# A change to a kernel

A Trainium2 kernel in raw Bass. Each change is traced through the code before it is run; then its result is given, and at the end why.

## The inputs

From the reference program:

~~~python
kernel_name = 'mk_gnn_resnorm_d4_gnn_r32_c984d5'
~~~

The reference program's inputs, by name, type and shape:

~~~text
x: float32 [3125, 32]
src: int32 [100000]
dst: int32 [100000]
edge_type_86: int32 [100000]
L0_gnn_weight: float32 [16, 32, 32]
L0_gnn_w_comp: float32 [86, 16]
L0_gnn_self_loop_weight: float32 [32, 32]
L0_gnn_A1_w: float32 [32, 32]
L0_gnn_A1_b: float32 [32]
L0_gnn_A2_w: float32 [32, 32]
L0_gnn_A2_b: float32 [32]
L0_gnn_rel_emb: float32 [86, 32]
L2_gnn_attn_w: float32 [64]
~~~

## The kernel

This version passes the check below. Parts that the changes do not touch are left out, as marked.

~~~python
from contextlib import ExitStack
from math import sqrt
import concourse.bass as bass
from concourse import mybir
F32, I32 = mybir.dt.float32, mybir.dt.int32
I8, BF16, F16, FP8, U8 = mybir.dt.int8, mybir.dt.bfloat16, mybir.dt.float16, mybir.dt.float8e4, mybir.dt.uint8
ALU, ACT, AX = mybir.AluOpType, mybir.ActivationFunctionType, mybir.AxisListType
P = 128
NODES, FEAT = 3125, 32
BLOCKS = -(-NODES // P)
NODES_PAD = BLOCKS * P
EDGES = 100000
TILES = -(-EDGES // P)
# ... lines 14 to 24 left out
SLOTS = 4
GROUPS = -(-TILES // SLOTS)
WINDOW = SLOTS * P
GROUPED = GROUPS * WINDOW
# ... lines 29 to 34 left out
DUO = 2
DUOS = GROUPS // DUO
WIDE = DUO * SLOTS
LINE = 4
LINES = GROUPS // LINE
LINE_DUOS = LINE // DUO
LINE_BUFS = 3
BATCH = 4
BATCHES = GROUPS // BATCH
BATCH_DUOS = BATCH // DUO
AHEAD = 11
SIDES = 14
PAGES = 5
DELAY = 2
ROW_PAGES = 6
STORE_DELAY = SIDES + 10
LINE_ROWS = 98
LINE_GROUPS = GROUPS // LINE_ROWS
# ... lines 53 to 79 stand in the diff
FIRST_SIDES = FIRST_STORED * P // PAGE - 1
MIXES = BASES + 1
# ... lines 82 to 84 left out
assert QUARTERS * PER_QUARTER == BASES
# ... lines 86 to 88 left out
PROJ = 2 * FEAT + SCORED
PROJ_AT, PROJ_PER_BANK = 100, 5
assert LINES * LINE == GROUPS == BATCHES * BATCH and PAIRS <= BANK and LINE_ROWS * LINE_GROUPS == GROUPS
assert DUOS * DUO == GROUPS and LINE_DUOS * DUO == LINE and BATCH_DUOS * DUO == BATCH == LINE and PICKED[-1] < DUOS
ADJ_COLS = BLOCKS * P
# ... lines 94 to 118 left out
class Chain:
    def __init__(self, eng, sem):
        self.eng, self.sem, self.count, self.loops = eng, sem, 0, []
    def value(self):
        total = self.count
        for var, per_turn, _, _ in self.loops:
            total = var * per_turn + total
        return total
    def link(self, instruction):
        self.step(instruction)
        self.wait()
# ... lines 130 to 136 left out
    def leave(self):
        _, per_turn, turns, start = self.loops.pop()
        assert self.count - start == per_turn, (self.count - start, per_turn)
        self.count = start + turns * per_turn
class Carver:
    def __init__(self, whole, words):
        self.whole, self.words, self.at = whole, words, 0
    def cut(self, cols, dt=F32, n=P, n0=0):
        size = {F32: 4, I32: 4, BF16: 2, F16: 2, FP8: 1, U8: 1}[dt]
        words = -(-cols * size // 4)
        ap = self.whole[n0:n0 + n, self.at:self.at + words]
        self.at += words
        assert self.at <= self.words, (self.at, self.words)
        return (ap if dt == F32 else ap.bitcast(dt))[:, 0:cols]
def gnn(nc, x_pad, edges, src_cols, pick_rows, dst_cols, next_cols, bases, dst_rows_in, rel_rows_in, a1_rows, a2_rows, rel_emb_cols,
         weight, w_comp, w_comp_t, self_loop, a1_t, a2_t, rel_emb, attn_w, out):
    ctx = ExitStack()
    with ctx:
        def sb(name, shape, dt=F32):
            return ctx.enter_context(nc.sbuf_tensor(name, shape, dt))
        def sem(name):
            return ctx.enter_context(nc.semaphore(name))
        feat_table = nc.dram_tensor("feat_table", [NODES_PAD, ROW], F32, kind="Internal").ap()
        dst_table = nc.dram_tensor("dst_table", [NODES_PAD, FEAT], F32, kind="Internal").ap()
# ... lines 161 to 167 stand in the diff
        dst_rows = sb("dst_rows", [P, BLOCKS, FEAT])
        agg = sb("agg", [P, BLOCKS, FEAT + 1])
        work = sb("work", [P, BLOCKS, FEAT])
        stat = sb("stat", [P, 4, BLOCKS])
        src_norm = sb("src_norm", [P, BLOCKS])
        dst_norm = sb("dst_norm", [P, BLOCKS])
        aggT = sb("aggT", [P, NODES_PAD])
        a12 = sb("a12", [FEAT + 1, PROJ])
        a1_n = sb("a1_n", [FEAT, SCORED])
        a2_n = sb("a2_n", [FEAT, SCORED])
        rel_emb_t = sb("rel_emb_t", [FEAT, RELS])
        sl = sb("sl", [FEAT, FEAT])
        attn = sb("attn", [P, 2 * FEAT])
        mix = sb("mix", [P, MIX_COLS, FEAT])
        rel_side = sb("rel_side", [RELS, REL_COLS])
        ident = sb("ident", [P, P])
        ones = sb("ones", [P, P])
        eps = sb("eps", [P, 1])
        spare = sb("spare", [P, 1])
        pair_no = sb("pair_no", [P, HOTS * BLOCKS], F16)
# ... lines 188 to 194 stand in the diff
        ADJ_WORDS = -(-BLOCKS * ADJ_COLS // 4)
        adj_words = sb("adj_words", [P, ADJ_WORDS])
        adj = adj_words[:, :].bitcast(FP8)[:, 0:BLOCKS * ADJ_COLS].rearrange("p (b n) -> p b n", b=BLOCKS)
        adj_bytes = adj_words[:, :].bitcast(U8)[:, 0:BLOCKS * ADJ_COLS].rearrange("p (b n) -> p b n", b=BLOCKS)
        old = Carver(adj_words, ADJ_WORDS)
# ... lines 200 to 202 left out
        lastT = old.cut(NODES_PAD, n=FEAT)
# ... lines 204 to 206 left out
        last_no, last_src = old.cut(BLOCKS, I32), old.cut(BLOCKS, I32)
        zeros = old.cut(BANK)
# ... lines 209 to 230 stand in the diff
        prep.at = stay.at
# ... lines 232 to 237 stand in the diff
        row_of = bad_words.bitcast(I32).rearrange("p (g k) -> p g k", k=SLOTS)
        carried = prep.cut(GROUPS)
        rel_line, dst_line = [prep.cut(LINE_GROUPS * WINDOW, I32, n=LINE_ROWS) for _ in range(2)]
        line_parts = prep.cut(2 * LINE_GROUPS * WINDOW, BF16, n=LINE_ROWS).rearrange("p (j e) -> p j e", j=2)
        q_whole, q_rest = [prep.cut(BLOCKS * SCORED).rearrange("p (b c) -> p b c", b=BLOCKS) for _ in range(2)]
        rel_parts = prep.cut(3 * REL_COLS, BF16, n=RELS).rearrange("p (j c) -> p j c", j=3)
        rel_rest = prep.cut(REL_COLS, n=RELS)
# ... lines 245 to 250 stand in the diff
        lines = sweep.cut(LINE_BUFS * LINE * WINDOW, BF16, n=SIDE).rearrange("p (h e) -> p h e", h=LINE_BUFS)
        score, weight_e = [sweep.cut(2 * WIDE).rearrange("p (h k) -> p h k", h=2) for _ in range(2)]
        dst_hot = sweep.cut(2 * LINE * SLOTS * HOTS, BF16).rearrange("p (h k d) -> p h k d", h=2, d=HOTS)
# ... lines 254 to 258 left out
        picked = sweep.cut(WIDE * PICK_WIDE * FEAT)
# ... lines 260 to 265 left out
        nothing = sweep.cut(DUO * PAGE * MIX_COLS, BF16, n=1)
        square_sums = sweep.cut(GROUPS)
        COUNTS, FETCHED, MIXED, PICK_AT_BANK, SMALL = [bank * BANK for bank in (0, 2, 4, 6, 7)]
        MOVED = MIXED + BANK + BANK - FEAT
        dense = Carver(arena, ARENA)
        dense.at = GROUPS * SLOTS + GROUPS + 1
        parts = dense.cut(2 * BLOCKS * (PARTS + 1), F16).rearrange("p (s b c) -> p s b c", s=2, b=BLOCKS)
        restart = dense.cut(BLOCKS * FEAT).rearrange("p (b f) -> p b f", b=BLOCKS)
        keep, unscale, last_keep = dense.cut(BLOCKS), dense.cut(BLOCKS), dense.cut(BLOCKS)
        s_src, s_dst, least, level, top = [dense.cut(BLOCKS) for _ in range(5)]
# ... lines 276 to 278 left out
        score_row = dense.cut(NODES_PAD)
        scaled = dense.cut(2 * BLOCKS * SOFT).rearrange("p (e b c) -> p e b c", e=2, b=BLOCKS)
        soft_parts = dense.cut(BLOCKS * 4 * SOFT, F16).rearrange("p (b h e c) -> p b h e c", b=BLOCKS, h=2, e=2)
        NODE_WORDS = NODES_PAD // 4
# ... lines 283 to 292 left out
        kept.at = ARENA - NODES // 4 - 1 - (PIECES + 1) * BLOCKS
# ... lines 294 to 302 left out
        ps = ctx.enter_context(nc.psum_tensor("ps", [P, 8 * BANK], F32))
# ... lines 304 to 310 left out
        def proj_blocks(n, first, last):
            banks = ps[:, n * BANK:n * BANK + PROJ_PER_BANK * PROJ_AT].rearrange("p (b c) -> p b c", c=PROJ_AT)
            return banks[:, :, first:last]
# ... lines 314 to 332 left out
        parts_split, first_parts_stored, parts_stored = sem("parts_split"), sem("first_parts_stored"), sem("parts_stored")
        rows_made, rows_stored = sem("rows_made"), sem("rows_stored")
        bad_counted, bad_summed = sem("bad_counted"), sem("bad_summed")
        flag_ready = sem("flag_ready")
        gathered = [sem(f"gathered_{u}") for u in range(AHEAD)]
# ... lines 338 to 345 stand in the diff
        squared, counts_out, counts_copied = sem("squared"), sem("counts_out"), sem("counts_copied")
        score_ready, weight_ready = sem("score_ready"), sem("weight_ready")
# ... lines 348 to 382 left out
        lastT_out, lastT_ready, current_out = sem("lastT_out"), sem("lastT_ready"), sem("current_out")
        root_in, root_out = sem("root_in"), sem("root_out")
# ... lines 385 to 391 stand in the diff
        TABLES = {P_REL: 2, P_SUM: 3, P_MAX: 5, P_SOFT: 6, P_OUTDEG: 6, P_PROP: 7}
# ... lines 393 to 401 left out
        def load_lines(eng, c):
            of, h = slice(c * LINE * WINDOW, (c + 1) * LINE * WINDOW), c % LINE_BUFS
            eng.dma_start(lines[0:RELS, h, :], line_table[0:1, of].to_broadcast([RELS, LINE * WINDOW]))\
               .then_inc(line_in[h], 16)
            eng.dma_start(lines[RELS:SIDE, h, :], line_table[1:2, of].to_broadcast([PAGE, LINE * WINDOW]))\
# ... lines 407 to 409 left out
        def _(sp):
            sp.dma_start(src_t, src_cols).then_inc(src_loaded, 16)
            for to, of in ((dst_t, dst_cols.rearrange("p (g k) -> p g k", k=SLOTS)),
                           (next_t, next_cols.rearrange("p (g k) -> p g k", k=SLOTS)), (base_t, bases),
                           (dst_line, dst_rows_in), (rel_line, rel_rows_in)):
                sp.dma_start(to, of).then_inc(edges_loaded, 16)
            loads = [(a12[:, 0:FEAT], a1_t), (a12[:, FEAT:2 * FEAT], a2_t),
# ... lines 417 to 419 left out
                     (attn[:], attn_w.to_broadcast([P, 2 * FEAT]))]
# ... lines 421 to 425 left out
            assert len(loads) == LOADS
            for dst, src in loads:
                sp.dma_start(dst, src).then_inc(inputs_loaded, 16)
# ... lines 429 to 436 stand in the diff
            sp.wait_ge(parts_split, 1)
            by_block = dst_parts.rearrange("(b p) (j c) -> p b j c", p=P, j=3)
# ... lines 439 to 444 stand in the diff
                    base = sp.value_load(base_t[0:1, g:g + 1], min_val=0, max_val=NODES_PAD - PAGE)
# ... lines 446 to 448 left out
                    sp.dma_start(agg_table[bass.ds(base, PAGE), :], agg_rows[n * PAGE:(n + 1) * PAGE, c % ROW_PAGES, :])\
# ... lines 450 to 460 stand in the diff
                        sp.wait_ge(parts_stored, 16)
                    base = sp.value_load(base_t[0:1, g:g + 1], min_val=0, max_val=NODES_PAD - PAGE)
                    sp.dma_start(side[RELS:SIDE, g % SIDES].rearrange("d j c -> d (j c)"),
                                 dst_parts[bass.ds(base, PAGE), :]).then_inc(side_in[g % SIDES], 16)
# ... lines 465 to 470 left out
                for g in range(GROUPS - STORE_DELAY, GROUPS):
                    store_rows(g)
                sp.wait_ge(rows_paged, 16 * GROUPS)
                sp.dma_start(agg[:, EARLY:BLOCKS - 1, 0:FEAT],
                             agg_table[EARLY * P:(BLOCKS - 1) * P, :].rearrange("(b p) f -> p b f", p=P)).then_inc(agg_loaded, 16)
                last = rows_of(BLOCKS - 1)
                sp.dma_start(agg[0:last, BLOCKS - 1, 0:FEAT], agg_table[(BLOCKS - 1) * P:NODES, :]).then_inc(agg_loaded, 16)
            def run_dense():
                by_block = out.rearrange("(b p) f -> p b f", p=P)
                for nth, (b0, b1) in enumerate(((0, EARLY), (EARLY, BLOCKS))):
# ... lines 481 to 483 left out
            def run_general():
                sp.dma_start(feat_table.rearrange("(b p) c -> p b c", p=P), rows[:]).then_inc(rows_stored, 16)
                for to, of in ((rel_rows[:, 0:FEAT], rel_emb), (wc, w_comp_t), (wb, weight)):
                    sp.dma_start(to, of).then_inc(embedding_in, 16)
# ... lines 488 to 511 left out
        def _(pool):
            def numbers(to, pattern, base, step):
                pool.iota(to, pattern=pattern, base=base, channel_multiplier=step,
                          allow_small_or_imprecise_dtypes=True).then_inc(constants_made, 1)
            numbers(pair_no[:], [[1, HOTS * BLOCKS]], 0, 0)
# ... lines 517 to 523 stand in the diff
                               pattern=[[-1, P]], channel_multiplier=1).then_inc(constants_made, 1)
            def gather(to, table, index, done):
# ... lines 526 to 537 left out
            def run_sweep():
                for d in range(AHEAD, DUOS):
# ... lines 540 to 582 left out
        def _(pe):
            pe.wait_ge(x_loaded, 16)
            pe.wait_ge(constants_made, CONSTANTS)
# ... lines 586 to 605 left out
            def run_sweep():
                pe.wait_ge(sweep_cleared, 1)
                def fetch(d):
# ... lines 609 to 613 left out
                    for k in range(WIDE):
                        g = d * DUO + k // SLOTS
                        if k % SLOTS == 0:
                            pe.wait_ge(side_in[g % SIDES], 16 * (g // SIDES + 1))
# ... lines 618 to 623 left out
                def count(g):
                    k0 = g % DUO * SLOTS
                    if k0 == 0:
                        pe.wait_ge(pairs_ready, g // DUO + 1)
# ... lines 628 to 644 left out
                def clear_mixed(at):
                    n = DUO * PAGE * MIX_COLS
                    nc.tensor.matmul(ps[:, at:at + n], nothing[:, 0:P], nothing[:, 0:n], start=True, stop=False)
                def mix_product(at, r, first, width, rows_of_slot, factors, last):
                    m0, m1 = r * PER_QUARTER, (r + 1) * PER_QUARTER if r < QUARTERS - 1 else MIXES
                    to = ps[r * FEAT:(r + 1) * FEAT, at + first * MIX_COLS:at + (first + width) * MIX_COLS]
                    return nc.tensor.matmul(to.rearrange("p (d m) -> p d m", m=MIX_COLS)[:, :, 0:m1 - m0], rows_of_slot,
                                            factors[:, :, m0:m1], start=False, stop=last, tile_position=(0, r * FEAT))
                def sum_mixed(d):
                    pe.wait_ge(mixed_ready, d + 1)
                    at, h, u = MIXED + d % 2 * BANK, d % 2, d % AHEAD
                    for k in range(WIDE):
                        first = k // SLOTS * PAGE + STARTS[k % SLOTS]
                        width = HOTS if k == SLOTS - 1 else WIDTH
# ... lines 659 to 661 left out
                    if d + 1 < DUOS:
                        if d >= 1:
                            pe.wait_ge(sumsT_copied, d)
                        if d % BATCH_DUOS == 0 and d >= BATCH_DUOS:
                            pe.wait_ge(moved_copied, d // BATCH_DUOS)
# ... lines 667 to 671 left out
                def times_bases(c):
                    pe.wait_ge(sumsT_copied, (c + 1) * BATCH_DUOS)
                    for m in range(MIX_COLS):
# ... lines 675 to 689 stand in the diff
                                                  stop=(j == PICK_DEEP - 1 and t == 1 and k % SLOTS == SLOTS - 1))
                    mm.then_inc(pick_used, 1)
                clear_mixed(MIXED)
                fetch(0)
                for g in range(DUO):
                    count(g)
                for d in range(DUOS):
                    if d + 1 < DUOS:
                        fetch(d + 1)
                        for g in range((d + 1) * DUO, (d + 2) * DUO):
                            count(g)
# ... lines 701 to 707 stand in the diff
                nc.tensor.matmul(ps[:, SMALL:SMALL + 1], ones[:], flag_parts[:, 0:1], start=True, stop=True)\
                  .then_inc(flags_summed, 1)
            def run_dense():
# ... lines 711 to 714 left out
                def first_propagation():
                    last_block = BLOCKS - 1
                    def first_products(j, first, last):
                        for b in range(first, last):
# ... lines 719 to 731 left out
                def neighbour_sum(before, half, cols):
                    parts_before = before - SETS + len(halves)
                    for n in range(SETS):
# ... lines 735 to 738 left out
                        for first, last in spans:
# ... lines 740 to 856 left out
        def _(act):
# ... lines 858 to 865 left out
            for nth, c in enumerate(range(0, NODES_PAD, BANK)):
                w = min(BANK, NODES_PAD - c)
                act.wait_ge(xT_out, nth + 1)
                a.copy(xT[0:FEAT, c:c + w], ps[0:FEAT, c:c + w]).then_inc(xT_ready, 1)
            for n in range(BLOCKS // PROJ_PER_BANK):
                act.wait_ge(projected, n + 1)
                last = a.copy(q_whole[:, n * PROJ_PER_BANK:(n + 1) * PROJ_PER_BANK, :], proj_blocks(n, 2 * FEAT, PROJ))
            last.then_inc(q_made, 1)
            for n in range(BLOCKS // PROJ_PER_BANK):
                own = slice(n * PROJ_PER_BANK, (n + 1) * PROJ_PER_BANK)
# ... lines 876 to 886 stand in the diff
                    act.wait_ge(counts_out, g + 1)
                    at = COUNTS + g % 2 * BANK
                    a.activation(squares, ps[:, at:at + PAIRS], ACT.Square, saturate=False,
                                 accum_out=square_sums[:, g:g + 1])\
                     .then_inc(squared, 1)
                    if g >= PAGES:
                        act.wait_ge(pages_moved, g - PAGES + 1)
                    a.activation(pages[:, g % PAGES], ps[:, at:at + PAIRS].rearrange("p (d b) -> p b d", d=PAGE), ACT.Copy,
                                 saturate=False).then_inc(counts_copied, 1)
                    act.wait_ge(squared, g + 1)
                def copy_sums(d):
                    act.wait_ge(mixed_used, d + 1)
                    c, n = d // BATCH_DUOS, d % BATCH_DUOS
# ... lines 900 to 902 left out
                    a.copy(sumsT[:, c % 2, :, n * DUO * PAGE:(n + 1) * DUO * PAGE],
                           ps[:, at:at + DUO * PAGE * MIX_COLS].rearrange("p (d m) -> p m d", m=MIX_COLS))\
                     .then_inc(sumsT_copied, 1)
                def copy_moved(c):
                    act.wait_ge(moved_out, c + 1)
                    if c >= ROW_PAGES:
                        act.wait_ge(rows_paged, 16 * BATCH * (c - ROW_PAGES + 1))
                    a.copy(agg_rows[:, c % ROW_PAGES, :], ps[0:BATCH * PAGE, MOVED:MOVED + FEAT]).then_inc(moved_copied, 1)
                def move_page(g):
                    base = act.value_load(base_t[0:1, g:g + 1], min_val=0, max_val=NODES_PAD - PAGE)
                    act.wait_ge(counts_copied, g + 1)
                    if g >= 1:
                        act.wait_ge(pages_moved, g)
                    a.activation(adj_bytes[:, :, bass.ds(base, PAGE)], page_bytes[:, g % PAGES], ACT.Copy)\
                     .then_inc(pages_moved, 1)
                PIECES_FROM = [-(-(final_after(PIECE * (e + 1)) + 1) // DUO) for e in range(PIECES)]
                assert all(at + BLOCKS <= until for at, until in zip(PIECES_FROM, PIECES_FROM[1:] + [DUOS]))
                def count_piece(n):
# ... lines 921 to 924 left out
                        act.wait_ge(pieces_out, n)
# ... lines 926 to 933 stand in the diff
                    if d >= 1:
                        copy_sums(d - 1)
                    c = d // LINE_DUOS
# ... lines 937 to 951 stand in the diff
                def root(nth, b0=0, b1=BLOCKS):
                    act.wait_ge(d_root_in, nth)
                    a.activation(stat[:, 2, b0:b1], stat[:, 1, b0:b1], ACT.Sqrt, bias=eps[:], scale=1.0 / FEAT)\
                     .then_inc(d_root_out, 1)
                def out_degrees(first, last):
                    for b in range(first, last):
# ... lines 958 to 970 left out
                def copy_score_row(first, last):
                    for c in range(first, last):
# ... lines 973 to 1030 left out
        def _(dve):
# ... lines 1032 to 1069 left out
            link(v.tensor_tensor(carried, dst_t[:, :, SLOTS - 1], next_base, ALU.is_equal))
            last_off = dst_off[:, :, SLOTS - 1]
            link(v.scalar_tensor_tensor(out=bad[:, :, SLOTS - 1], in0=last_off, scalar=float(WIDTH), in1=carried,
                                        op0=ALU.is_ge, op1=ALU.is_gt))
            for k in range(SLOTS - 1):
                link(v.tensor_scalar(bad[:, :, k], dst_off[:, :, k], float(PAIR_DSTS[k]), None, ALU.is_ge))
            link(v.scalar_tensor_tensor(out=bad, in0=dst_t, scalar=float(NODES), in1=bad, op0=ALU.is_lt, op1=ALU.mult))
            link(v.tensor_reduce(flag_parts[:, 1:2], bad, AX.XY, ALU.max))
            link(v.tensor_scalar(bad, dst_off, 0.0, None, ALU.is_lt))
            link(v.tensor_reduce(flag_parts[:, 2:3], bad, AX.XY, ALU.max))
            link(v.tensor_tensor(bad, dst_t, next_t, ALU.is_gt))
            link(v.tensor_reduce(flag_parts[:, 3:4], bad, AX.XY, ALU.max))
            link(v.tensor_tensor(bad[:, :, 0], dst_t[:, :, SLOTS - 2], next_base, ALU.is_equal))
            link(v.tensor_reduce(flag_parts[:, 4:5], bad[:, 0:GROUPS - 1, 0], AX.X, ALU.max))
            link(v.tensor_tensor(bad[:, :, 0], next_base, own_base, ALU.subtract))
            link(v.tensor_scalar(bad[:, :, 1], bad[:, :, 0], float(PAGE), None, ALU.is_gt))
            link(v.tensor_reduce(flag_parts[:, 5:6], bad[:, 0:GROUPS - 1, 1], AX.X, ALU.max))
            link(v.tensor_scalar(flag_parts[:, 6:7], base_t[:, 0:1], 0.0, None, ALU.is_gt))
            link(v.tensor_scalar(flag_parts[:, 7:8], base_t[:, GROUPS - 1:GROUPS], float(NODES - PAGE), None, ALU.is_lt))
# ... lines 1089 to 1095 left out
            link(v.scalar_tensor_tensor(out=last_off, in0=carried, scalar=0.0, in1=last_off,
                                        op0=ALU.is_equal, op1=ALU.mult))
            link(v.scalar_tensor_tensor(out=last_off, in0=carried, scalar=float(WIDTH), in1=last_off,
                                        op0=ALU.mult, op1=ALU.add))
            by_slot = src_t.rearrange("p (g k) -> p g k", k=SLOTS)
            dve.wait_ge(src_loaded, 16)
# ... lines 1102 to 1111 stand in the diff
            link(v.tensor_scalar(next_no[:], hot_no[:], 1.0, None, ALU.add))
            dve.wait_ge(pick_loaded, 16)
# ... lines 1114 to 1116 left out
            link(v.tensor_tensor(pick_codes, pick_high, pick_line, ALU.add))
            dve.sem_inc(codes_made, 1)
            link(v.tensor_scalar(pick_of, block_of, PICK_WIDE - 1, None, ALU.bitwise_and))
            for first, every, at in PICK_SETS:
                own = pick_of.rearrange("p g k -> p (g k)")
                own = own[:, PICKED[first] * WIDE:].rearrange("p (d k) -> p d k", k=WIDE)[:, ::at]
                for w in range(PICK_WIDE):
                    link(v.tensor_scalar(pick_mask[:, first::every, :, w], own, float(w), 1.0 / PICK_SCALE,
                                         ALU.is_equal, ALU.mult))
            dve.wait_ge(x_loaded, 16)
            link(v.memset(x_parts[:, :, BLOCKS:PICK_DEEP * PICK_WIDE, :], 0.0))
# ... lines 1128 to 1135 left out
            link(v.tensor_copy(side[0:RELS], rel_parts.unsqueeze(1).to_broadcast([RELS, SIDES, 3, REL_COLS])))
# ... lines 1137 to 1150 left out
            def run_sweep():
                chain = Chain(dve, sweep_steps)
# ... lines 1153 to 1158 stand in the diff
                    h = c % LINE_BUFS
                    dve.wait_ge(line_in[h], 32 * (c // LINE_BUFS + 1))
                    own = lines[:, h, :]
                    v.tensor_scalar(own, own, side_no[0:SIDE, 1:2], None, ALU.is_equal).then_inc(lines_ready, 1)
# ... lines 1163 to 1169 stand in the diff
                def make_rows(d):
                    n = [P, WIDE, P // 2, 2]
                    v.tensor_tensor(row_hot[:, d % 2].rearrange("p k (v i) -> p k v i", i=2),
                                    row_no[:].rearrange("p (v i) -> p v i", i=2).unsqueeze(1).to_broadcast(n),
                                    slots_of(row_twice, d).rearrange("p g k i -> p (g k) i").unsqueeze(2).to_broadcast(n),
                                    ALU.is_equal)
                def make_pairs(d, k0, k1):
                    if k0 == 0 and d >= 2:
                        dve.wait_ge(pairs_used, (d - 1) * DUO)
                    for k in range(k0, k1):
                        n = PAIR_DSTS[k % SLOTS] * BLOCKS
                        last = v.tensor_scalar(pair_hot[:, d % 2, k, 0:n], pair_no[:, 0:n],
                                               pair_of[:, d * DUO + k // SLOTS, k % SLOTS:k % SLOTS + 1], None, ALU.is_equal)
                    if k1 == WIDE:
                        last.then_inc(pairs_ready, 1)
# ... lines 1185 to 1197 left out
                def make_last(d):
# ... lines 1199 to 1201 left out
                    v.tensor_tensor(mixed[:, d % 2, :, :, BASES], next_no[:].unsqueeze(1).to_broadcast(n),
                                    slots_of(last_off_1, d).rearrange("p g k -> p (g k)").unsqueeze(2).to_broadcast(n),
                                    ALU.is_equal)
                def weigh(d):
                    at = d % LINE_DUOS * WIDE
                    dve.wait_ge(weight_ready, d + 1)
                    step(v.scalar_tensor_tensor(out=weighted,
                                                in0=weight_e[:, d % 2, :].unsqueeze(2).to_broadcast([P, WIDE, HOTS]), scalar=0.0,
                                                in1=dst_hot[:, d // LINE_DUOS % 2, at:at + WIDE, :], op0=ALU.max, op1=ALU.mult))
                def make_mixed(d):
                    chain.wait()
                    n = [P, WIDE, HOTS, BASES]
# ... lines 1214 to 1229 stand in the diff
                    dve.wait_ge(pick_used, PICK_DEEP * (c + 1))
                    n = [P, WIDE * PICK_WIDE, FEAT]
                    step(v.tensor_tensor(picked.rearrange("p (w f) -> p w f", f=FEAT),
                                         ps[:, PICK_AT_BANK:PICK_AT_BANK + WIDE * PICK_WIDE * FEAT]
                                         .rearrange("p (w f) -> p w f", f=FEAT),
                                         pick_mask[:, c].rearrange("p k w -> p (k w)").unsqueeze(2).to_broadcast(n), ALU.mult))
                def add_halves():
                    half = PICK_WIDE // 2
                    chain.wait()
                    dve.sem_inc(pick_read, 1)
                    step(v.tensor_tensor(picked_of[:, :, 0:half], picked_of[:, :, 0:half], picked_of[:, :, half:PICK_WIDE], ALU.add))
# ... lines 1241 to 1244 left out
                make_dst_hot(0)
                make_rows(0)
# ... lines 1247 to 1253 stand in the diff
                        make_pairs(d + 1, 0, 3)
                    scores_of(d)
# ... lines 1256 to 1264 left out
                        make_pairs(d + 1, 6, WIDE)
                    if picked_now is not None:
# ... lines 1267 to 1278 stand in the diff
                dve.wait_ge(pages_moved, GROUPS)
                link(v.tensor_reduce(flag_parts[:, 1:2], square_sums, AX.X, ALU.max))
# ... lines 1281 to 1285 left out
            def run_dense():
# ... lines 1287 to 1293 left out
                def over(per_node, b0, b1, cols=FEAT):
                    return per_node[:, b0:b1].unsqueeze(2).to_broadcast([P, b1 - b0, cols])
                def centered(b0, b1):
                    own = x[:, b0:b1, :]
                    link(v.tensor_reduce(stat[:, 0, b0:b1], own, AX.X, ALU.add))
                    link(v.scalar_tensor_tensor(out=own, in0=over(stat[:, 0, :], b0, b1), scalar=-1.0 / FEAT, in1=own,
                                                op0=ALU.mult, op1=ALU.add))
                    link(v.tensor_tensor(work[:, b0:b1, :], own, own, ALU.mult))
# ... lines 1302 to 1321 left out
                def first_norm(nth, b0, b1):
                    own = x[:, b0:b1, :]
# ... lines 1324 to 1433 left out
                def soft_start(half):
                    b0, b1 = halves[half]
                    own, new = total[:, b0:b1, :], work[:, b0:b1, :]
# ... lines 1437 to 1690 left out
    after = np.full((GROUPED,), NOWHERE, np.int32)
# ... lines 1692 to 1720 left out
~~~

## The check

Each version is built for the chip and then run in the instruction-level simulator with its race detector on. The run must end, and the outputs must be finite and agree with the reference within bounds. A version can fail by a data race, a semaphore race, a deadlock, NaN or inf, wrong values, a read of memory that it has not written, or a refusal by the build. The simulator fills memory that was never written with NaN and refuses most reads of bytes that still belong to an earlier tile.

## Change 1, to the kernel above

~~~diff
--- before.py
+++ after.py
@@ -53,27 +53,28 @@
 NOWHERE = NODES_PAD - 1
 PICK_WIDE = 4
 PICK_DEEP = -(-BLOCKS // PICK_WIDE)
-PICK_RING = 4
 PICK_SCALE = 128.0
 PICK_LIMIT = 500.0
-PICK_UNITS = ((2, 2, 2, 1), (3, 2, 2))
+PICK_UNITS = ((3, 2, 2),)
 def pick_plan():
     starts, units, picked, at = [], {}, [], 1
-    while at + len(PICK_UNITS[len(picked) % 2]) + 1 < DUOS:
+    while at + len(PICK_UNITS[len(picked) % len(PICK_UNITS)]) + 1 < DUOS:
         c, deep = len(picked), 0
-        for d, n in enumerate(PICK_UNITS[c % 2]):
+        for d, n in enumerate(PICK_UNITS[c % len(PICK_UNITS)]):
             units[at + d] = [(c, j) for j in range(deep, deep + n)]
             deep += n
         assert deep == PICK_DEEP
         starts.append(at)
-        at += len(PICK_UNITS[c % 2])
+        at += len(PICK_UNITS[c % len(PICK_UNITS)])
         picked.append(at + 1)
     return starts, units, picked
 PICK_STARTS, UNITS_AT, PICKED = pick_plan()
 PICKS = len(PICKED)
 PICK_READ_AT = {d - 1: c for c, d in enumerate(PICKED)}
-CODES_AT = {c if c < 2 else DUO * PICK_STARTS[c - 1] + SIDES: c for c in range(PICKS)}
-assert len(CODES_AT) == PICKS
+PICK_BATCHES = [units for _, units in sorted(UNITS_AT.items())]
+PICK_PLACES = len(PICK_UNITS[0])
+CODES_AT = {n if n < PICK_PLACES else DUO * (d - 1) + SIDES: n for n, d in enumerate(sorted(UNITS_AT))}
+assert len(CODES_AT) == len(PICK_BATCHES) and len(set(PICK_UNITS)) == 1
 PICK_TURN = sum(len(units) for units in PICK_UNITS)
 PICK_SETS = [(n, len(PICK_UNITS), PICK_TURN) for n in range(len(PICK_UNITS))]
 FIRST_STORED = 5
@@ -161,7 +162,7 @@
         dst_parts = nc.dram_tensor("dst_parts", [NODES_PAD, 3 * REL_COLS], BF16, kind="Internal").ap()
         agg_table = nc.dram_tensor("agg_table", [NODES_PAD, FEAT], F32, kind="Internal").ap()
         line_table = nc.dram_tensor("line_table", [2, GROUPED], BF16, kind="Internal").ap()
-        pick_table = nc.dram_tensor("pick_table", [PICKS, DUO * WINDOW], F16, kind="Internal").ap()
+        pick_table = nc.dram_tensor("pick_table", [PICKS, PICK_DEEP, DUO * WINDOW], F16, kind="Internal").ap()
         rel_table = nc.dram_tensor("rel_table", [RELS, REL_ROW], F32, kind="Internal").ap()
         x = sb("x", [P, BLOCKS, FEAT])
         rows = sb("rows", [P, BLOCKS, ROW])
@@ -188,7 +189,7 @@
         row_no = sb("row_no", [P, P], BF16)
         hot_no = sb("hot_no", [P, HOTS], BF16)
         next_no = sb("next_no", [P, HOTS], BF16)
-        pick_no = sb("pick_no", [P, PICK_DEEP])
+        pick_no, pick_from = sb("pick_no", [P, 1]), sb("pick_from", [P, PICK_DEEP])
         side_no = sb("side_no", [P, 2])
         flags = sb("flags", [1, 2], I32)
         flag_parts = sb("flag_parts", [P, 10])
@@ -209,22 +210,24 @@
         edge, src_row, dst_row = old.cut(EDGE_COLS, I32), old.cut(ROW), old.cut(FEAT)
         score_g, edge_no, val = old.cut(4), old.cut(1), old.cut(FEAT + 1)
         start_g = old.cut(BLOCKS * FEAT).rearrange("p (b f) -> p b f", b=BLOCKS)
-        ARENA = 23880
+        ARENA = 23872
         arena = sb("arena", [P, ARENA])
         stay = Carver(arena, ARENA)
         src_t = stay.cut(GROUPS * SLOTS, I32)
         base_t = stay.cut(GROUPS + 1, I32)
-        pair_of, dst_off, last_off_1 = [stay.cut(GROUPS * SLOTS).rearrange("p (g k) -> p g k", k=SLOTS) for _ in range(3)]
+        pair_of = stay.cut(GROUPS * SLOTS).rearrange("p (g k) -> p g k", k=SLOTS)
+        own_off, last_off_1 = [stay.cut(GROUPS * SLOTS, BF16).rearrange("p (g k) -> p g k", k=SLOTS) for _ in range(2)]
         row_twice = stay.cut(2 * GROUPS * SLOTS, BF16).rearrange("p (g k i) -> p g k i", k=SLOTS, i=2)
         xp = stay.cut(AHEAD * WIDE * SCORED).rearrange("p (u k c) -> p u k c", u=AHEAD, k=WIDE)
         side = stay.cut(SIDES * 3 * REL_COLS, BF16, n=SIDE).rearrange("p (u j c) -> p u j c", u=SIDES, j=3)
-        codes = stay.cut(2 * DUO * WINDOW, F16).rearrange("p (h e) -> p h e", h=2)
+        first_hot = stay.cut(PICK_UNITS[0][0] * DUO * WINDOW, F16)
         pick_mask = stay.cut(PICKS * WIDE * PICK_WIDE, F16).rearrange("p (c k w) -> p c k w", c=PICKS, k=WIDE)
         pick = Carver(aggT, NODES_PAD)
         pick.at = NODES_PAD - 2 * PICK_DEEP * PICK_WIDE * FEAT // 2
         x_parts = pick.cut(2 * PICK_DEEP * PICK_WIDE * FEAT, F16).rearrange("p (t b f) -> p t b f", t=2, f=FEAT)
         pick.at = 0
-        pick_hot = pick.cut(PICK_RING * DUO * WINDOW, F16).rearrange("p (j e) -> p j e", j=PICK_RING)
+        pick_hot = [first_hot] + [pick.cut(n * DUO * WINDOW, F16) for n in PICK_UNITS[0][1:]]
+        assert pick.at <= NODES_PAD - 2 * PICK_DEEP * PICK_WIDE * FEAT // 2
         q_parts = aggT[:, 0:BLOCKS * 3 * REL_COLS // 2 + 1].bitcast(BF16)[:, 0:BLOCKS * 3 * REL_COLS]\
             .rearrange("p (b j c) -> p b j c", b=BLOCKS, j=3)
         prep = Carver(arena, ARENA)
@@ -232,6 +235,7 @@
         xT = prep.cut(NODES_PAD, n=FEAT + 1)
         dst_words, next_words = prep.cut(GROUPS * SLOTS), prep.cut(GROUPS * SLOTS)
         dst_t, next_t = [of.bitcast(I32).rearrange("p (g k) -> p g k", k=SLOTS) for of in (dst_words, next_words)]
+        dst_off, not_last = [prep.cut(GROUPS * SLOTS).rearrange("p (g k) -> p g k", k=SLOTS) for _ in range(2)]
         block_of = prep.cut(GROUPS * SLOTS, I32).rearrange("p (g k) -> p g k", k=SLOTS)
         bad_words = prep.cut(GROUPS * SLOTS)
         bad = bad_words.rearrange("p (g k) -> p g k", k=SLOTS)
@@ -245,6 +249,7 @@
         norm_parts = prep.cut(2 * FEAT + 4, n=1)
         pick_line, pick_high = rel_line[0:PICKS, :], dst_line[0:PICKS, :]
         pick_codes = line_parts[0:PICKS, 0, :].bitcast(F16)
+        shifted = Carver(adj_words, ADJ_WORDS).cut(PICK_DEEP * DUO * WINDOW, F16, n=PICKS).rearrange("p (j e) -> p j e", j=PICK_DEEP)
         pick_of = row_of
         sweep = Carver(arena, ARENA)
         sweep.at = stay.at
@@ -338,8 +343,9 @@
         line_in = [sem(f"line_in_{h}") for h in range(LINE_BUFS)]
         side_in = [sem(f"side_in_{u}") for u in range(SIDES)]
         side_made = sem("side_made")
-        pick_loaded, codes_made, codes_stored = sem("pick_loaded"), sem("codes_made"), sem("codes_stored")
-        code_in = [sem(f"code_in_{h}") for h in range(2)]
+        pick_loaded, codes_made, codes_shifted, codes_stored = [sem(of) for of in
+                                                                ("pick_loaded", "codes_made", "codes_shifted", "codes_stored")]
+        code_in = [sem(f"code_in_{h}") for h in range(PICK_PLACES)]
         pick_hots, pick_used, pick_read = sem("pick_hots"), sem("pick_used"), sem("pick_read")
         lines_ready, fetched = sem("lines_ready"), sem("fetched")
         pairs_ready, pairs_used = sem("pairs_ready"), sem("pairs_used")
@@ -385,7 +391,7 @@
         result_ready, stored = sem("result_ready"), sem("stored")
         LOADS = 13
         EDGE_LOADS = 5
-        CONSTANTS = 7
+        CONSTANTS = 8
         serial = {p: p * TILES for p in range(6)}
         summed = [p for p in range(6) if p != P_MAX]
         nth_sum = {p: n + 1 for n, p in enumerate(summed)}
@@ -429,8 +435,6 @@
             sp.wait_ge(lines_made, 1)
             sp.dma_start(line_table.rearrange("j (p e) -> p j e", p=LINE_ROWS), line_parts).then_inc(lines_stored, 16)
             sp.dma_start(pick_line, pick_rows).then_inc(pick_loaded, 16)
-            sp.wait_ge(codes_made, 1)
-            sp.dma_start(pick_table, pick_codes).then_inc(codes_stored, 16)
             sp.wait_ge(lines_stored, 16)
             sp.wait_ge(projected, BLOCKS // PROJ_PER_BANK)
             load_lines(sp, 0)
@@ -439,6 +443,8 @@
             sp.dma_start(by_block[:, 0:FIRST_STORED], q_parts[:, 0:FIRST_STORED]).then_inc(first_parts_stored, 16)
             def run_sweep():
                 sp.wait_ge(first_parts_stored, 16)
+                sp.wait_ge(codes_shifted, 1)
+                sp.dma_start(pick_table, shifted).then_inc(codes_stored, 16)
                 sp.wait_ge(codes_stored, 16)
                 def store_rows(g):
                     c, n = g // BATCH, g % BATCH
@@ -450,11 +456,14 @@
                       .then_inc(rows_paged, 16)
                 for g in range(GROUPS):
                     if g in CODES_AT:
-                        c = CODES_AT[g]
-                        if c >= 2:
-                            sp.wait_ge(pick_hots, (c - 1) * PICK_DEEP)
-                        sp.dma_start(codes[:, c % 2, :], pick_table[c:c + 1, :].to_broadcast([P, DUO * WINDOW]))\
-                          .then_inc(code_in[c % 2], 16)
+                        n = CODES_AT[g]
+                        (c, j), deep, place = PICK_BATCHES[n][0], len(PICK_BATCHES[n]), n % PICK_PLACES
+                        if n == 1:
+                            sp.wait_ge(parts_stored, 16)
+                        if n >= PICK_PLACES:
+                            sp.wait_ge(pick_used, j + deep + PICK_DEEP * (c - 1))
+                        sp.dma_start(pick_hot[place], pick_table[c:c + 1, j:j + deep, :].rearrange("c j e -> c (j e)")
+                                     .to_broadcast([P, deep * DUO * WINDOW])).then_inc(code_in[place], 16)
                     if g >= SIDES:
                         sp.wait_ge(fetched, (g - SIDES) // DUO + 1)
                     if g == FIRST_SIDES:
@@ -517,7 +526,8 @@
             numbers(row_no[:], [[1, P]], 0, 0)
             numbers(hot_no[:], [[1, HOTS]], 0, 0)
             numbers(side_no[:, 0:1], [[1, 1]], 0, 1)
-            numbers(pick_no[:], [[P, PICK_DEEP]], 0, 1)
+            numbers(pick_no[:], [[1, 1]], 0, 1)
+            numbers(pick_from[:], [[-P, PICK_DEEP]], 0, 0)
             pool.memset(ident[:], 0.0).then_inc(constants_made, 1)
             pool.wait_ge(constants_made, CONSTANTS - 1)
             pool.affine_select(out=ident[:], in_=ident[:], compare_op=ALU.not_equal, fill=1.0, base=0,
@@ -675,15 +685,16 @@
                         mm = nc.tensor.matmul(ps[0:BATCH * PAGE, MOVED:MOVED + FEAT], sumsT[:, c % 2, m, :], mix[:, m, :],
                                               start=(m == 0), stop=(m == MIX_COLS - 1))
                     mm.then_inc(moved_out, 1)
-                def pick_unit(c, j):
-                    u = c * PICK_DEEP + j
-                    pe.wait_ge(pick_hots, u + 1)
+                def pick_unit(n, c, j):
+                    at_unit = (j - PICK_BATCHES[n][0][1]) * DUO * WINDOW
+                    pe.wait_ge(pick_hots, n + 1)
                     if j == 0:
                         pe.wait_ge(pick_read, c)
                     for k in range(WIDE):
                         at = PICK_AT_BANK + k * PICK_WIDE * FEAT
                         for t in range(2):
-                            mm = nc.tensor.matmul(ps[:, at:at + PICK_WIDE * FEAT], pick_hot[:, u % PICK_RING, k * P:(k + 1) * P],
+                            mm = nc.tensor.matmul(ps[:, at:at + PICK_WIDE * FEAT],
+                                                  pick_hot[n % PICK_PLACES][:, at_unit + k * P:at_unit + (k + 1) * P],
                                                   x_parts[:, t, j * PICK_WIDE:(j + 1) * PICK_WIDE, :]
                                                   .rearrange("p b f -> p (b f)"),
                                                   start=(j == 0 and t == 0 and k % SLOTS == 0),
@@ -701,7 +712,7 @@
                     if d % BATCH_DUOS == 0 and d >= BATCH_DUOS:
                         times_bases(d // BATCH_DUOS - 1)
                     for c, j in UNITS_AT.get(d, []):
-                        pick_unit(c, j)
+                        pick_unit(d - PICK_STARTS[0], c, j)
                     sum_mixed(d)
                 times_bases(BATCHES - 1)
                 pe.wait_ge(flags_counted, 1)
@@ -876,11 +887,16 @@
                 a.copy(rows[:, own, FEAT:ROW], proj_blocks(n, 0, FEAT))
                 last = a.copy(dst_rows[:, own, :], proj_blocks(n, FEAT, 2 * FEAT))
             last.then_inc(rows_made, 1)
+            act.wait_ge(codes_made, 1)
+            for j in range(PICK_DEEP):
+                last = a.activation(shifted[:, j, :], pick_codes, ACT.Identity, bias=pick_from[0:PICKS, j:j + 1])
+            last.then_inc(codes_shifted, 1)
             act.wait_ge(parts_split, 1)
             act.dma_start(dst_parts.rearrange("(b p) (j c) -> p b j c", p=P, j=3)[:, FIRST_STORED:BLOCKS],
                           q_parts[:, FIRST_STORED:BLOCKS]).then_inc(parts_stored, 16)
             def run_sweep():
                 act.wait_ge(sweep_cleared, 1)
+                act.wait_ge(codes_stored, 16)
                 act.wait_ge(lines_stored, 16)
                 load_lines(act, 1)
                 def copy_counts(g):
@@ -926,8 +942,7 @@
                     a.activation(counted[:, 0:PIECE], adj[:, b, e * PIECE:(e + 1) * PIECE], ACT.Copy, saturate=False,
                                  accum_out=src_counts[:, e, b:b + 1]).then_inc(pieces_out, 1)
                 load_lines(act, 2)
-                for g in range(DUO):
-                    copy_counts(g)
+                copy_counts(0)
                 for d in range(DUOS):
                     act.wait_ge(score_ready, d + 1)
                     a.activation(weight_e[:, d % 2, :], score[:, d % 2, :], ACT.Tanh, scale=1.0 / sqrt(FEAT))                     .then_inc(weight_ready, 1)
@@ -937,15 +952,17 @@
                     if d % LINE_DUOS == 0 and c >= 1 and c + 2 < LINES:
                         act.wait_ge(fetched, d)
                         load_lines(act, c + 2)
-                    if d % BATCH_DUOS == 0 and d >= BATCH_DUOS:
-                        copy_moved(d // BATCH_DUOS - 1)
-                    for g in range(d * DUO, (d + 1) * DUO):
-                        if g + DELAY < GROUPS:
-                            copy_counts(g + DELAY)
-                        move_page(g)
+                    for g in range(d * DUO + 1, (d + 1) * DUO + 1):
+                        if g < GROUPS:
+                            copy_counts(g)
+                        if g >= DELAY:
+                            move_page(g - DELAY)
+                        if g % DUO and d % BATCH_DUOS == 0 and d >= BATCH_DUOS:
+                            copy_moved(d // BATCH_DUOS - 1)
                     for e, at in enumerate(PIECES_FROM):
                         if 0 <= d - at < BLOCKS:
                             count_piece(e * BLOCKS + d - at)
+                move_page(GROUPS - 1)
                 copy_sums(DUOS - 1)
                 copy_moved(BATCHES - 1)
             def run_dense():
@@ -1102,10 +1119,11 @@
             link(v.tensor_scalar(block_of, by_slot, 7, None, ALU.logical_shift_right))
             link(v.tensor_scalar(row_of, by_slot, P - 1, None, ALU.bitwise_and))
             link(v.tensor_copy(row_twice, row_of.unsqueeze(3).to_broadcast([P, GROUPS, SLOTS, 2])))
-            link(v.tensor_tensor(last_off_1, dst_t, next_t, ALU.not_equal))
+            link(v.tensor_tensor(not_last, dst_t, next_t, ALU.not_equal))
+            link(v.tensor_copy(own_off, dst_off))
             link(v.scalar_tensor_tensor(out=pair_of, in0=dst_off, scalar=float(BLOCKS), in1=block_of,
                                         op0=ALU.mult, op1=ALU.add))
-            link(v.scalar_tensor_tensor(out=last_off_1, in0=dst_off, scalar=1.0, in1=last_off_1, op0=ALU.add, op1=ALU.mult))
+            link(v.scalar_tensor_tensor(out=last_off_1, in0=dst_off, scalar=1.0, in1=not_last, op0=ALU.add, op1=ALU.mult))
             dve.wait_ge(constants_made, CONSTANTS)
             link(v.tensor_scalar(side_no[:, 1:2], side_no[:, 0:1], float(RELS), float(RELS), ALU.is_ge, ALU.mult))
             link(v.tensor_tensor(side_no[:, 1:2], side_no[:, 0:1], side_no[:, 1:2], ALU.subtract))
@@ -1153,6 +1171,7 @@
                 link, step = chain.link, chain.step
                 link(v.memset(nothing, 0.0))
                 link(v.memset(square_sums, 0.0))
+                dve.wait_ge(codes_stored, 16)
                 link(v.memset(adj_bytes[:, :, NODES - PAGE:ADJ_COLS], 0))
                 dve.sem_inc(sweep_cleared, 1)
                 def make_lines(c):
@@ -1163,7 +1182,7 @@
                 def make_dst_hot(c):
                     n = [P, LINE * SLOTS, HOTS]
                     link(v.tensor_tensor(dst_hot[:, c % 2], hot_no[:].unsqueeze(1).to_broadcast(n),
-                                         dst_off[:, c * LINE:(c + 1) * LINE, :].rearrange("p g k -> p (g k)").unsqueeze(2)
+                                         own_off[:, c * LINE:(c + 1) * LINE, :].rearrange("p g k -> p (g k)").unsqueeze(2)
                                          .to_broadcast(n), ALU.is_equal))
                 def slots_of(per_slot, d):
                     return per_slot[:, d * DUO:(d + 1) * DUO]
@@ -1214,16 +1233,9 @@
                     v.tensor_tensor(mixed[:, d % 2, :, :, 0:BASES],
                                     fetched_of(d)[:, :, SCORED:REL_COLS].unsqueeze(2).to_broadcast(n),
                                     weighted.unsqueeze(3).to_broadcast(n), ALU.mult).then_inc(mixed_ready, 1)
-                def make_pick_hot(c, j):
-                    u = c * PICK_DEEP + j
-                    if j == 0:
-                        if c == 0:
-                            dve.wait_ge(first_parts_stored, 16)
-                            dve.wait_ge(parts_stored, 16)
-                        dve.wait_ge(code_in[c % 2], 16 * (c // 2 + 1))
-                    if u >= PICK_RING:
-                        dve.wait_ge(pick_used, u - PICK_RING + 1)
-                    v.tensor_scalar(pick_hot[:, u % PICK_RING, :], codes[:, c % 2, :], pick_no[:, j:j + 1], None, ALU.is_equal)\
+                def make_pick_hots(n):
+                    dve.wait_ge(code_in[n % PICK_PLACES], 16 * (n // PICK_PLACES + 1))
+                    v.tensor_scalar(pick_hot[n % PICK_PLACES], pick_hot[n % PICK_PLACES], pick_no[:], None, ALU.is_equal)\
                      .then_inc(pick_hots, 1)
                 picked_of = picked.rearrange("p (k w f) -> p k w f", k=WIDE, w=PICK_WIDE)
                 def mask_picked(c):
@@ -1247,7 +1259,7 @@
                 make_pairs(0, 0, WIDE)
                 make_lines(1)
                 for d in range(DUOS):
-                    c, own = d // LINE_DUOS, UNITS_AT.get(d, [])
+                    c = d // LINE_DUOS
                     picked_now, more = PICK_READ_AT.get(d), d + 1 < DUOS
                     products_of(d)
                     if more:
@@ -1267,12 +1279,10 @@
                         add_pairs(picked_now)
                     if d % LINE_DUOS == 1 and c + 1 < LINES:
                         make_dst_hot(c + 1)
-                    for n in own[0:1]:
-                        make_pick_hot(*n)
                     make_last(d)
                     weigh(d)
-                    for n in own[1:]:
-                        make_pick_hot(*n)
+                    if d in UNITS_AT:
+                        make_pick_hots(d - PICK_STARTS[0])
                     make_mixed(d)
                     if d % LINE_DUOS == 0 and c >= 1 and c + 1 < LINES:
                         make_lines(c + 1)
~~~

### Trace

1. Hunks in order.
- Plan: `PICK_UNITS = ((3, 2, 2),)`, new `PICK_BATCHES`, `PICK_PLACES` and `CODES_AT` keyed per batch.
- `pick_table` gains a `PICK_DEEP` axis. `pick_no` becomes [P, 1], and `pick_from` [P, 7] is new.
- Arena: `ARENA` 23872, `own_off` and `last_off_1` in BF16, `first_hot` in place of `codes`; `pick_hot` becomes a list of three places, two of them in `aggT`.
- `dst_off` moves to `prep`, and `not_last` is new there. `shifted` lies in `adj_words`.
- Semaphores: `codes_shifted` is new, `code_in` has three; `CONSTANTS = 8`.
- SP: the table store moves into `run_sweep`, and code loads go per batch straight into `pick_hot`.
- Pool: one more iota.
- PE: `pick_unit(n, c, j)`.
- ACT: makes `shifted`, waits for `codes_stored`, and reorders `copy_counts`, `move_page` and `copy_moved`.
- DVE: `not_last`, `own_off`, a wait on `codes_stored` and an in-place `make_pick_hots`.

2. Plan by hand. BLOCKS = 25, TILES = 782, GROUPS = 196, DUOS = 98, PICK_DEEP = 7, and 3+2+2 = 7. The loop runs while at + 4 < 98, so at = 1, 4, ..., 91: PICKS = 31. `PICKED[c]` = 3c+5, last 95, below 98. `UNITS_AT` has keys 1..93, so there are 93 batches and batch n belongs to duo n+1.
`PICK_TURN` = 3 and `PICK_SETS` = [(0, 1, 3)]: `own` starts at duo 5, and 93 duos taken every third give 31, equal to `pick_mask[:, 0::1]`. The masks agree.

3. Now `CODES_AT`. For n < 3 the keys are 0, 1, 2. Otherwise the key is `DUO * (d - 1) + SIDES` = 2n + 14. First trips: n = 3 gives 20, n = 4 gives 22. Middle: n = 46 gives 106. Last: n = 90 gives 194, n = 91 gives 196, n = 92 gives 198. All 93 keys differ, so `assert len(CODES_AT) == len(PICK_BATCHES)` holds.
The consumer is `for g in range(GROUPS):` with `if g in CODES_AT:`, and g ends at 195. Do keys 196 and 198 ever match? They do not.

4. Could another line issue those two loads? The load is `sp.dma_start(pick_hot[place], pick_table[...]...).then_inc(code_in[place], 16)`, wholly new text in this hunk. The lines left out after it are unchanged. Before the change the loads went to `codes`, a name now gone, and `pick_hot` was a tensor written by DVE alone. The later printed loop, `for g in range(GROUPS - STORE_DELAY, GROUPS)`, only calls `store_rows(g)`. No printed line loads batches 91 and 92, and unchanged text could not have done so in this form.

5. Who waits for them? On DVE, `if d in UNITS_AT: make_pick_hots(d - PICK_STARTS[0])` runs for d = 92 with n = 91: `dve.wait_ge(code_in[1], 16 * (91 // 3 + 1))` = 496. Loads to place 1 are n = 1, 4, ..., 88, which is 30 of them, or 480. At d = 93, n = 92 on place 2 would also ask for 496 against 480.
For comparison, n = 90 on place 0 asks for 496, and loads 0, 3, ..., 90 number 31, giving 496; that one is met.
So DVE stops at d = 92. PE then stops in `pick_unit` at `pe.wait_ge(pick_hots, 92)`, with only 91 increments made. ACT stops for want of later scores. SP waits for rows that never come.

6. Does the sweep run that far? `flag_parts[:, 1:2]` is reduced from `square_sums` after the sweep's loop, and PE's `flags_summed` matmul also follows it, so the sweep precedes that flag. The loop over d is Python-unrolled, with no exit inside.

7. Is anything certain to fail earlier? Place reuse: for n >= 3 SP waits for `pick_used` at j + deep + 7(c-1), the unit count through batch n-3. For n = 3 that is 3. It closes. DVE rewrites a place in place after `code_in`, and PE reads it after `pick_hots`: ordered.
The two `aggT` places take 1024 words each, 2048 <= 3200 - 896 = 2304. Place 1 waits for `parts_stored` at n = 1 and `first_parts_stored` comes before; place 2 follows on the same issuing queue, so both waits precede it.

8. ACT order. At d = 0, copies 1 and 2 and page move 0. Middle d = 50: copy 101, move 99, `copy_moved(24)`, copy 102, move 100. At d = 97: copy 195, move 193, then move 194, then `move_page(195)`. PE's `count(2d+2)` comes before `sum_mixed(d)`, so the copy ahead of `copy_moved` does not block it; `copy_moved` itself follows only `copy_counts(2d+1)`, counted one duo earlier. `copy_counts` needs pages through g-5 moved, and g-3 already is. No cycle there.

9. Operands. `shifted` holds code - 128j through Identity with a [PICKS, 1] bias; ScalarE takes scale and bias as the Trainium skill's page on ScalarE states. `pick_from` is made under `CONSTANTS`, and DVE waits for 8; whether ACT's order includes that runs through `codes_made`, which DVE raises after that wait. F16 in and out of SBUF on one partition range is legal. `own_off` in BF16 holds small offsets, compared with `hot_no`.
`shifted` in `adj_words` takes 3584 of 20000 words. The adjacency memset waits for `codes_stored`, and so does ACT before its sweep.

10. One possible race: DVE's `memset(nothing)` and `memset(square_sums)` come before its wait on `codes_stored`, while ACT may still be reading `pick_codes` in `line_parts`, a `prep` cut over the same arena. The offsets lie in lines left out, so overlap cannot be shown. The arena total cannot be formed either (SCORED and REL_COLS are unseen); `stay` shrinks by about 200 words while `prep` gains 1568.

11. Weighing: the missing loads of batches 91 and 92 are met on every schedule, by plain arithmetic, and leave DVE waiting at duo 92 on `code_in[1]` for 496 with 480 available. The race of step 10 is only possible. The forecast is a hang near the end of the sweep.

Verdict before the run: it deadlocks (chance of passing: 4 in 100).

### Result

The version deadlocked.

~~~text
DeadlockException: Deadlock detected!
simulate(): machine quiescent with 44 timeline(s) still parked — deadlock:
  core 0 I-20678: parked on SemWait { wait: SyncWait { sync_type: semaphore, id: 159, ant_name: Some("pick_hots"), wait_mode: sem_ge_imm, wait_value: Some(92), wait_reg: None }, receive_overhead_ns: 29 }
  core 0 I-206
~~~

## Trying a fix

Steps 3 to 5 found this fault. The only complete entry of the cut message, `pick_hots` at 92, is PE's wait for batch 91; `CODES_AT` keys that load at 196, outside `range(GROUPS)`. Batch 92, at 198, needs the same repair: distinct keys of at most 195.

~~~diff
--- before.py
+++ after.py
@@ -74,6 +74,7 @@
 PICK_BATCHES = [units for _, units in sorted(UNITS_AT.items())]
 PICK_PLACES = len(PICK_UNITS[0])
-CODES_AT = {n if n < PICK_PLACES else DUO * (d - 1) + SIDES: n for n, d in enumerate(sorted(UNITS_AT))}
-assert len(CODES_AT) == len(PICK_BATCHES) and len(set(PICK_UNITS)) == 1
+CODES_AT = {n if n < PICK_PLACES else min(DUO * (d - 1) + SIDES, GROUPS - len(UNITS_AT) + n): n
+            for n, d in enumerate(sorted(UNITS_AT))}
+assert len(CODES_AT) == len(PICK_BATCHES) and max(CODES_AT) < GROUPS and len(set(PICK_UNITS)) == 1
 PICK_TURN = sum(len(units) for units in PICK_UNITS)
 PICK_SETS = [(n, len(PICK_UNITS), PICK_TURN) for n in range(len(PICK_UNITS))]
~~~

Batches 89 to 92 get keys 192 to 195; earlier keys stay, and all 93 remain distinct. Each place keeps its `pick_used` wait. At key 195 SP waits for the picks of duo 90, whose side rows and codes are already requested, so no cycle appears. No space changes. A wrong value, or a fault after the sweep that the hang hid, remains the main risk; the closed load schedule outweighs it. Chance of passing: 84 in 100.

The patched version passed the check.

The run confirms that bringing keys 196 and 198 inside the loop ends the hang, and that no second fault shows in the simulator; the patched version was not run on a chip. The patch cures the fault. Batches 90 to 92 now have keys 193 to 195, so SP takes their `pick_used` waits before the side loads of those groups. `max(CODES_AT) < GROUPS` only guards the keys.

## Why change 1 failed

The rule that decides the case comes from the code: each waited increment needs an issued load, and a load is issued only for a key that `for g in range(GROUPS)` visits.

Before the change the keys `DUO * PICK_STARTS[c - 1] + SIDES` for 27 picks ended at 192, inside the loop, so the `assert` on their number was enough. A chip would hang too (not run), since no DMA ever supplies the missing increments.

The trace in hindsight. The true cause was reached. Steps 3 to 5 decided it, and they hold. The recount agrees on 31 picks, 93 batches and 2048 of 2304 words in `aggT`.

Step 4 rested partly on left-out SP lines, by the argument that unchanged text could not load `pick_hot` in its new form. The first result bears it out. Step 10's possible race over `line_parts` did not show in the patched version: the checker reported nothing there, though the offsets are not printed.

To carry over. When a change schedules loads through a dictionary keyed by loop index, compute the last keys against the loop's range. An assert on the number of keys does not show that each one is visited.
